# A change to a kernel

A Trainium2 kernel in raw Bass. Each change is traced through the code before it is run; then its result is given, and at the end why.

## The inputs

From the reference program:

~~~python
kernel_name = 'mk_decoder_postln_d4_seqx_r8_b645d0'
~~~

The reference program's inputs, by name, type and shape:

~~~text
x: float32 [4, 512, 128]
ctx_1024: float32 [4, 154, 128]
mask_BxSxS2_ik1: int32 [4, 512, 154]
mask_Bx1xSxS2_bk1: bool [4, 1, 512, 154]
L0_attn_Wq: float32 [128, 128]
L0_attn_bq: float32 [128]
L0_attn_Wk: float32 [128, 128]
L0_attn_bk: float32 [128]
L0_attn_Wv: float32 [128, 128]
L0_attn_bv: float32 [128]
L0_attn_Wo: float32 [128, 128]
L0_attn_bo: float32 [128]
L0_xattn_Wq: float32 [128, 128]
L0_xattn_bq: float32 [128]
L0_xattn_Wk: float32 [128, 128]
L0_xattn_bk: float32 [128]
L0_xattn_Wv: float32 [128, 128]
L0_xattn_bv: float32 [128]
L0_xattn_gamma: float32 [128]
L0_xattn_beta: float32 [128]
L0_ffn_w1_w: float32 [512, 128]
L0_ffn_w1_s: float32 [512]
L0_ffn_w2_w: float32 [512, 128]
L0_ffn_w2_s: float32 [512]
L0_ffn_h1_w: float32 [512, 512]
L0_ffn_h1_s: float32 [512]
L0_ffn_h2_w: float32 [512, 512]
L0_ffn_h2_s: float32 [512]
L0_ffn_w3_w: float32 [128, 512]
L0_ffn_w3_s: float32 [128]
L1_attn_W_in: float32 [128, 512]
L1_attn_conv_w: float32 [256, 4]
L1_attn_conv_b: float32 [256]
L1_attn_W_x: float32 [256, 40]
L1_attn_W_dt: float32 [8, 256]
L1_attn_b_dt: float32 [256]
L1_attn_A_log: float32 [256, 16]
L1_attn_D: float32 [256]
L1_attn_W_out: float32 [256, 128]
L1_xattn_Wq: float32 [128, 128]
L1_xattn_bq: float32 [128]
L1_xattn_Wk: float32 [128, 128]
L1_xattn_bk: float32 [128]
L1_xattn_Wv: float32 [128, 128]
L1_xattn_bv: float32 [128]
L1_xattn_Wo: float32 [128, 128]
L1_xattn_bo: float32 [128]
L1_ffn_w_q: float32 [128, 512]
L1_ffn_w_k: float32 [128, 512]
L1_ffn_w_gate: float32 [128, 64]
L1_ffn_value_experts: float32 [8, 8, 128, 64]
L1_ffn_output_experts: float32 [8, 8, 64, 128]
L2_attn_w_q: float32 [128, 1024]
L2_attn_w_kv: float32 [128, 1024]
L2_attn_w_o: float32 [1024, 128]
L2_attn_k_weights: float32 [1, 16, 1, 64]
L2_xattn_Wq: float32 [128, 128]
L2_xattn_bq: float32 [128]
L2_xattn_Wk: float32 [128, 128]
L2_xattn_bk: float32 [128]
L2_xattn_Wv: float32 [128, 128]
L2_xattn_bv: float32 [128]
L2_xattn_Wo: float32 [128, 128]
L2_xattn_bo: float32 [128]
L2_ffn_dw_kernel: float32 [128, 1, 3]
L2_ffn_dw_bias: float32 [128]
L2_ffn_pw_w: float32 [128, 128]
L2_ffn_pw_b: float32 [128]
L2_ffn_router_w: float32 [8, 128]
L2_ffn_router_b: float32 [8]
L2_ffn_expert_w: float32 [8, 128, 128]
L2_ffn_expert_b: float32 [8, 128]
L2_ffn_out_w: float32 [128, 128]
L2_ffn_out_b: float32 [128]
L2_ffn_norm_w: float32 [128]
L2_ffn_ff_down_w: float32 [32, 128]
L2_ffn_ff_down_b: float32 [32]
L2_ffn_ff_up_w: float32 [128, 32]
L2_ffn_ff_up_b: float32 [128]
L3_attn_W_down: float32 [128, 128]
L3_attn_tokeys: float32 [16, 8, 8]
L3_attn_toqueries: float32 [16, 8, 8]
L3_attn_tovalues: float32 [16, 8, 8]
L3_attn_W_unify: float32 [128, 128]
L3_attn_b_unify: float32 [128]
L3_xattn_Wq: float32 [128, 128]
L3_xattn_Wk: float32 [128, 128]
L3_xattn_Wv: float32 [128, 128]
L3_xattn_Wo: float32 [128, 128]
L3_ffn_shared_gate: float32 [128, 352]
L3_ffn_shared_up: float32 [128, 352]
L3_ffn_shared_down: float32 [352, 128]
L3_ffn_routed_gate: float32 [7, 128, 352]
L3_ffn_routed_up: float32 [7, 128, 352]
L3_ffn_routed_down: float32 [7, 352, 128]
L3_ffn_Wr: float32 [128, 7]
L3_ffn_routing_bias: float32 [7]
~~~

## The kernel

This version passes the check below. Parts that the changes do not touch are left out, as marked.

~~~python
from contextlib import ExitStack, contextmanager
import numpy as np
import concourse.bass as bass
from concourse import mybir
F32 = mybir.dt.float32
BF16 = mybir.dt.bfloat16
I32 = mybir.dt.int32
U8 = mybir.dt.uint8
ACT = mybir.ActivationFunctionType
ALU = mybir.AluOpType
AX = mybir.AxisListType
P = 128
BATCH, SEQ, CTX, D = 4, 512, 154, 128
NT = SEQ // P
KT2 = CTX // 2
H, DH = 16, 8
PARTS = 3
TERMS = PARTS * PARTS
ROWS = TERMS * DH
TWO_ONES = float(np.array([0x3F803F80], np.uint32).view(np.float32)[0])
MASKED = -float(2 ** 40)
EPS = 1e-5
PB = 2
VW = 32
SMALL = ["wq", "wk", "wv", "wo", "bv", "bo", "bq", "bk"]
RESIDENT = {}
for _a in ("L0a", "L0x", "L1x", "L2x", "L3a", "L3x"):
    RESIDENT[_a] = [(n, 1 if n in ("bq", "bk") else D) for n in SMALL]
RESIDENT["L0a"] += [("cos", SEQ), ("sin", SEQ), ("rot", D)]
RESIDENT["L0x"] += [("gamma", D), ("beta", D)]
# ... lines 31 to 38 left out
HID = 352
HID_TILES = [(0, 128), (128, 128), (256, 96)]
EXPERTS3 = 8
STREAMED = {"L0f": [("w1", 512), ("w2", 512), ("h1", 2048), ("h2", 2048), ("w3", 512), ("s3", D),
# ... lines 43 to 45 left out
CONSTS = [("ident", P), ("desc", 8), ("half", 8), ("one", P), ("spread", 2 * P)]
def columns(groups):
    at, out = 0, {}
    for g, items in groups.items():
        for n, c in items:
            out[g, n] = (at, c)
            at += c
    return out, at
R_AT, R_N = columns({"const": CONSTS} | RESIDENT)
S_AT = {g: columns({g: items}) for g, items in STREAMED.items()}
S_N = max(n for _, n in S_AT.values())
GROUPS = ["const"] + list(RESIDENT)
B_CONSTS = [("ident", P), ("tri", P), ("triT", P), ("sel", 4 * P), ("selhe", 4 * 8 * P), ("stacked", 32)]
B_AT, B_N = columns({"b": B_CONSTS})
@contextmanager
def phase(k, *names):
    nc = k.nc
    assert len(names) <= len(k.pool), (len(names), len(k.pool))
    s = dict(zip(names, k.pool))
    with nc.Block() as block:
        yield block, s
    used = k.pool[:len(names)]
    nc.sync.sem_clear(range(used[0].num, used[-1].num + 1))
    nc.all_engine_barrier()
class Chain:
    def __init__(self, eng, sem):
        self.eng, self.sem, self.n = eng, sem, 0
    def __call__(self, ins):
        ins.then_inc(self.sem, 1)
        self.n += 1
        self.eng.wait_ge(self.sem, self.n)
def w(k, group, name, rows=P):
    at, n = R_AT[group, name]
    return k.weights[0:rows, at:at + n]
def ws(k, group, name, rows=P):
    at, n = S_AT[group][0][group, name]
    return k.stream[0:rows, at:at + n]
def wb(k, name, rows=P):
    at, n = B_AT["b", name]
    return k.bconst[0:rows, at:at + n]
def norm_vector(k, dve, chain, s, y, bias=None):
    chain(dve.tensor_tensor(k.resid[:, :, :], y, k.x[:, :, :], ALU.add))
    norm_stats(k, dve, chain, s["var_ready"], s["rstd_ready"], 1)
    for t in range(NT):
        last = dve.tensor_scalar(k.x[:, t, :], k.resid[:, t, :], k.mv[:, t, 0:1], k.rstd[:, t:t + 1],
                                 ALU.subtract, ALU.mult)
    last.then_inc(s["x_ready"], 1)
def norm_stats(k, dve, chain, var_ready, rstd_ready, n):
    for t in range(NT):
        last = dve.bn_stats(k.stats[:, t, :], k.resid[:, t, :])
    chain(last)
    for t in range(NT):
        last = dve.bn_aggr(k.mv[:, t, :], k.stats[:, t, :])
    last.then_inc(var_ready, 1)
    dve.wait_ge(rstd_ready, n)
def norm_gpsimd(k, pool, s, n=1, eps=EPS):
    pool.wait_ge(s["var_ready"], n)
    pool.tensor_scalar(k.vareps[:, :], k.mv[:, :, 1], eps, None, ALU.add).then_inc(s["eps_added"], 1)
    pool.wait_ge(s["eps_added"], n)
    pool.tensor_tensor(k.rstd[:, :], k.vareps[:, :], k.minus_half, ALU.pow).then_inc(s["rstd_ready"], 1)
def norm_tensor(k, pe, s, bank):
    pe.wait_ge(s["x_ready"], 1)
    for t in range(NT):
        last = pe.transpose(k.ps[:, bank, t * P:(t + 1) * P], k.x[:, t, :], k.ident)
    last.then_inc(s["xT_ready"], 1)
def norm_scalar(k, act, s, bank):
    act.wait_ge(s["xT_ready"], 1)
    act.copy(k.xT[:, :], k.ps[:, bank, :])
NORM_SEMS = ("var_ready", "eps_added", "rstd_ready", "x_ready", "xT_ready")
def small_attention(k, name, scale, keys, kv_rows, q_src, kv_src, biased=True, v_biased=True, masks=None,
                    scrambled=False, feed=None):
    nc, ps = k.nc, k.ps
    NK = keys // kv_rows
    self_ = keys == SEQ
    with ExitStack() as ctx:
        def sb(n, shape, dt):
            return ctx.enter_context(nc.sbuf_tensor(f"{name}_{n}", shape, dt))
        qs = sb("qs", [P, H, SEQ], BF16)
        ks = sb("ks", [P, H, keys], BF16)
        v = sb("v", [P, NK, H, VW], F32)
        z = sb("z", [P, H // 4, SEQ], F32)
        probs = sb("probs", [P, PB, NK, SEQ], F32)
        if masks:
            mask_q = sb("mask_q", [P, NT, CTX], BF16)
            mask_k = sb("mask_k", [KT2, 2, SEQ], BF16)
        with ExitStack() as inner:
            def sbi(n, shape, dt):
                return inner.enter_context(nc.sbuf_tensor(f"{name}_{n}", shape, dt))
            qf = sbi("qf", [P, SEQ], F32)
            kf = sbi("kf", [P, keys], F32)
            rq = sbi("rq", [P, SEQ], F32)
            rk = sbi("rk", [P, keys], F32)
            qp = sbi("qp", [P, PARTS, SEQ], BF16)
            kp = sbi("kp", [P, PARTS, keys], BF16)
            if masks:
                wide_q = sbi("raw_q", [P, masks[0].shape[2]], I32)
                wide_k = sbi("raw_k", [KT2, masks[1].shape[2]], I32)
                raw_q, raw_k = wide_q[:, :], wide_k[:, :]
                if masks[0].shape[2] != NT * CTX:
                    raw_q, raw_k = raw_q.bitcast(U8), raw_k.bitcast(U8)
                raw_q = raw_q.rearrange("p (t k) -> p t k", t=NT)
                raw_k = raw_k.rearrange("p (t q) -> p t q", t=2)
            if feed:
                feed(k, sbi)
            with phase(k, "chain", "q_proj", "k_proj", "v_proj", "q_sb", "k_sb", "q_parts", "k_parts", "q_stacked",
                       "k_stacked", "q_turned", "k_turned", "cleared",
                       "ones", "masks_in", "source", "rot") as (block, s):
                @block.tensor
                def _(pe):
                    if name == "L0a":
                        pe.matmul(ps[:, 7, :], w(k, name, "rot"), k.xT[:, :], start=True, stop=True).then_inc(s["rot"], 1)
                        pe.wait_ge(s["source"], 1)
                    if name == "L3a":
                        pe.matmul(ps[:, 7, :], w(k, name, "down"), k.xT[:, :], start=True, stop=True).then_inc(s["rot"], 1)
                        pe.wait_ge(s["source"], 1)
                    pe.matmul(ps[:, 0, :], w(k, name, "wq"), q_src[:, :], start=True, stop=True).then_inc(s["q_proj"], 1)
                    pe.matmul(ps[:, 1, 0:keys], w(k, name, "wk"), kv_src[:, :], start=True, stop=True
                              ).then_inc(s["k_proj"], 1)
                    for t in range(NK):
                        last = pe.matmul(ps[0:kv_rows, 2, t * D:(t + 1) * D], kv_src[:, t * kv_rows:(t + 1) * kv_rows],
                                         w(k, name, "wv"), start=True, stop=True)
                    last.then_inc(s["v_proj"], 1)
                @block.scalar
                def _(act):
                    if name == "L3a":
                        act.wait_ge(s["rot"], 1)
                        act.copy(k.src[:, :], ps[:, 7, :]).then_inc(s["source"], 1)
                    act.wait_ge(s["q_proj"], 1)
                    qin, qout = ps[:, 0, :], qf[:, :]
                    if scrambled:
                        qin = ps[:, 0, :].rearrange("p (hi lo) -> p lo hi", lo=16)
                        qout = qf[:, :].rearrange("p (lo hi) -> p lo hi", lo=16)
                    act.activation(qout, qin, ACT.Identity, bias=w(k, name, "bq") if biased else 0.0
                                   ).then_inc(s["q_sb"], 1)
                    act.wait_ge(s["k_proj"], 1)
                    act.activation(kf[:, :], ps[:, 1, 0:keys], ACT.Identity, bias=w(k, name, "bk") if biased else 0.0
                                   ).then_inc(s["k_sb"], 1)
                @block.vector
                def _(dve):
                    chain = Chain(dve, s["chain"])
                    if name == "L0a":
                        chain(dve.tensor_tensor(rq[:, :], k.xT[:, :], w(k, name, "cos"), ALU.mult))
                        dve.wait_ge(s["rot"], 1)
                        chain(dve.tensor_tensor(qf[:, :], ps[:, 7, :], w(k, name, "sin"), ALU.mult))
                        dve.tensor_tensor(k.src[:, :], rq[:, :], qf[:, :], ALU.add).then_inc(s["source"], 1)
                        dve.wait_ge(s["source"], 1)
                    chain(dve.memset(v[:, :, :, :], 0.0))
                    dve.memset(v[0:kv_rows, :, :, DH:DH + 1], 1.0)
                    for full, rest, parts, ready, done in ((qf, rq, qp, s["q_sb"], s["q_parts"]),
                                                           (kf, rk, kp, s["k_sb"], s["k_parts"])):
                        dve.wait_ge(ready, 1)
                        chain(dve.tensor_copy(parts[:, 0, :], full[:, :]))
                        chain(dve.tensor_tensor(rest[:, :], full[:, :], parts[:, 0, :], ALU.subtract))
                        chain(dve.tensor_copy(parts[:, 1, :], rest[:, :]))
                        dve.tensor_tensor(parts[:, 2, :], rest[:, :], parts[:, 1, :], ALU.subtract).then_inc(done, 1)
                    if kv_rows < P:
                        dve.memset(probs[64:P, :, :, :], 0.0)
                    dve.wait_ge(s["v_proj"], 1)
                    for t in range(NK):
                        out = v[0:kv_rows, t, :, 0:DH]
                        pv = ps[0:kv_rows, 2, t * D:(t + 1) * D].rearrange("p (h d) -> p h d", h=H)
                        if v_biased:
                            dve.tensor_tensor(out, pv, w(k, name, "bv", kv_rows).rearrange("p (h d) -> p h d", h=H),
                                              ALU.add)
                        else:
                            dve.tensor_copy(out, pv)
                    if masks:
                        dve.wait_ge(s["masks_in"], 32)
                        dve.tensor_scalar(mask_q[:, :, :], raw_q, 0.0, MASKED, masks[2], ALU.mult)
                        dve.tensor_scalar(mask_k[:, :, :], raw_k, 0.0, MASKED, masks[2], ALU.mult)
                @block.gpsimd
                def _(pool):
                    pool.memset(qs[64:P, :, :].rearrange("p h t -> p (h t)").bitcast(F32), 0.0).then_inc(s["cleared"], 1)
                    pool.memset(ks[64:P, :, :].rearrange("p h t -> p (h t)").bitcast(F32), TWO_ONES
                                ).then_inc(s["ones"], 1)
                @block.sync
                def _(sp):
                    if masks:
                        sp.dma_start(wide_q[:, :], masks[0][bass.ds(k.b, 1)].rearrange("o p k -> p (o k)")
                                     ).then_inc(s["masks_in"], 16)
                        sp.dma_start(wide_k[:, :], masks[1][bass.ds(k.b, 1)].rearrange("o p q -> p (o q)")
                                     ).then_inc(s["masks_in"], 16)
                    N = PARTS * DH
                    sp.wait_ge(s["q_parts"], 1)
                    for p in range(PARTS):
                        sp.dma_start(qs[DH * p:DH * (p + 1), :, :], qp[:, p, :]).then_inc(s["q_stacked"], 16)
                    sp.wait_ge(s["k_parts"], 1)
                    for p in range(PARTS):
                        sp.dma_start(ks[DH * p:DH * (p + 1), :, :], kp[:, p, :]).then_inc(s["k_stacked"], 16)
                    sp.wait_ge(s["q_stacked"], 16 * PARTS)
                    sp.wait_ge(s["cleared"], 1)
                    for to, at, n in ((N, DH, 2 * DH), (N + 2 * DH, 0, DH), (2 * N, 2 * DH, DH), (2 * N + DH, 0, 2 * DH)):
                        sp.dma_start(qs[to:to + n, :, :], qs[at:at + n, :, :]).then_inc(s["q_turned"], 16)
                    sp.wait_ge(s["k_stacked"], 16 * PARTS)
                    sp.wait_ge(s["ones"], 1)
                    for to in (N, 2 * N):
                        sp.dma_start(ks[to:to + N, :, :], ks[0:N, :, :]).then_inc(s["k_turned"], 16)
                    sp.wait_ge(s["q_turned"], 16 * 4)
                    sp.wait_ge(s["k_turned"], 16 * 2)
        attend(k, name, scale, keys, kv_rows, NK, self_, qs, ks, v, z, probs,
               (mask_q, mask_k) if masks else None, sb)
        small_output(k, name, z, scrambled, sb, biased=name not in ("L3x",))
def attend(k, name, scale, keys, kv_rows, NK, self_, qs, ks, v, z, probs, masks, sb):
    nc, ps = k.nc, k.ps
    G = 4
    LOOK = 6
    UNITS = NT if self_ else 2
    PER = NT // UNITS
    RING = 3
    MT_BANK, ST_BANK, Z_BANK = 3, 4, 6
    negmax = sb("negmax", [P, NT, H], F32)
    rest = sb("rest", [P, H // G, NT, G], F32)
    mparts = sb("mparts", [P, H // G, NT, PARTS, G], BF16)
    mt = sb("mt", [PARTS * G, H // G, SEQ], BF16)
    mt_ps = ps[:, MT_BANK, :].bitcast(BF16)
    with phase(k, "chain", "scores", "maxed", "split", "mt_ready", "mt_sb", "mt_row", "scoresT", "exped", "head_done",
               "z_out") as (block, s):
        @block.tensor
        def _(pe):
            def scores(h, qt):
                i, t = h * UNITS + qt // PER, qt % PER
                if t == 0 and i >= RING:
                    pe.wait_ge(s["maxed"], i - RING + 1)
                out = ps[:, i % RING, 256 * t:256 * t + keys]
                last = pe.matmul(out, qs[:, h, qt * P:(qt + 1) * P], ks[:, h, :], start=True, stop=not masks)
                if masks:
                    last = pe.matmul(out, wb(k, "ident"), masks[0][:, qt, :], start=False, stop=True)
                if t == PER - 1:
                    last.then_inc(s["scores"], 1)
            def turn_maxima(g):
                pe.wait_ge(s["split"], g + 1)
                if g:
                    pe.wait_ge(s["mt_sb"], g)
                for t in range(NT):
                    last = pe.transpose(mt_ps[0:PARTS * G, t * P:(t + 1) * P],
                                        mparts[:, g, t, :, :].rearrange("p a b -> p (a b)"), wb(k, "ident"))
                last.then_inc(s["mt_ready"], 1)
            def scores_turned(h, t):
                if h % G == 0 and t == 0:
                    pe.wait_ge(s["mt_row"], 16 * (h // G + 1))
                i = h * NK + t
                if i >= 2:
                    pe.wait_ge(s["exped"], i - 1)
                out = ps[0:kv_rows, ST_BANK + i % 2, :]
                last = pe.matmul(out, ks[:, h, t * kv_rows:(t + 1) * kv_rows], qs[:, h, :], start=True, stop=not masks)
                if masks:
                    last = pe.matmul(out, wb(k, "ident")[0:KT2, 0:KT2], masks[1][:, t, :], start=False, stop=True)
                last.then_inc(s["scoresT"], 1)
            def weigh(h, t):
                g, o = h // G, VW * (h % G)
                pe.wait_ge(s["exped"], h * NK + t + 1)
                if h % G == 0 and t == 0 and g >= 2:
                    pe.wait_ge(s["z_out"], g - 1)
                last = pe.matmul(ps[o:o + VW, Z_BANK + g % 2, :], v[:, t, h, :], probs[:, h % PB, t, :],
                                 start=t == 0, stop=t == NK - 1, tile_position=(0, o))
                if t == NK - 1:
                    last.then_inc(s["head_done"], 1)
            for step in range(-LOOK, H + 1):
                if (step + LOOK) % G == 0 and 0 < step + LOOK <= H:
                    turn_maxima((step + LOOK) // G - 1)
                for t in range(NT):
                    if step + LOOK < H:
                        scores(step + LOOK, t)
                    if 0 <= step < H and t < NK:
                        scores_turned(step, t)
                    if 0 <= step - 1 < H and t < NK:
                        weigh(step - 1, t)
        @block.vector
        def _(dve):
            chain = Chain(dve, s["chain"])
            def maxima(h):
                for u in range(UNITS):
                    i = h * UNITS + u
                    dve.wait_ge(s["scores"], i + 1)
                    if self_:
                        src, out = ps[:, i % RING, 0:keys], negmax[:, u, h:h + 1]
                    else:
                        src = ps[:, i % RING, :].rearrange("p (t k) -> p t k", t=2)[:, :, 0:keys]
                        out = negmax[:, 2 * u:2 * u + 2, h]
                    dve.tensor_reduce(out, src, AX.X, ALU.max, negate=True).then_inc(s["maxed"], 1)
            def split(g):
                m = negmax[:, :, g * G:(g + 1) * G]
                dve.wait_ge(s["maxed"], (g + 1) * G * UNITS)
                chain(dve.tensor_copy(mparts[:, g, :, 0, :], m))
                chain(dve.tensor_tensor(rest[:, g], m, mparts[:, g, :, 0, :], ALU.subtract))
                chain(dve.tensor_copy(mparts[:, g, :, 1, :], rest[:, g]))
                dve.tensor_tensor(mparts[:, g, :, 2, :], rest[:, g], mparts[:, g, :, 1, :], ALU.subtract
                                  ).then_inc(s["split"], 1)
            for h in range(H):
                maxima(h)
                if h % G == G - 1:
                    split(h // G)
        @block.scalar
        def _(act):
            def copy_out(g):
                act.wait_ge(s["head_done"], (g + 1) * G)
                act.copy(z[:, g, :], ps[:, Z_BANK + g % 2, :]).then_inc(s["z_out"], 1)
            for step in range(-LOOK, H):
                if (step + LOOK) % G == 0 and 0 < step + LOOK <= H:
                    g = (step + LOOK) // G - 1
                    act.wait_ge(s["mt_ready"], g + 1)
                    act.copy(mt[:, g, :], mt_ps[0:PARTS * G, 0:SEQ]).then_inc(s["mt_sb"], 1)
                if step >= 0:
                    for t in range(NK):
                        i = step * NK + t
                        if step >= PB and t == 0:
                            act.wait_ge(s["head_done"], step - PB + 1)
                        act.wait_ge(s["scoresT"], i + 1)
                        act.activation(probs[0:kv_rows, step % PB, t, :], ps[0:kv_rows, ST_BANK + i % 2, :], ACT.Exp,
                                       scale=scale).then_inc(s["exped"], 1)
                if step >= 2 and (step - 1) % G == G - 1:
                    copy_out((step - 1) // G)
            copy_out(H // G - 1)
        @block.sync
        def _(sp):
            for g in range(H // G):
                sp.wait_ge(s["mt_sb"], g + 1)
                sp.dma_start(qs[ROWS:ROWS + PARTS, g * G:(g + 1) * G, :], mt[:, g, :]).then_inc(s["mt_row"], 16)
def small_output(k, name, z, scrambled, sb, biased):
    nc, ps = k.nc, k.ps
    inv = sb("inv", [P, NT, H, 1], F32)
    zn = sb("zn", [P, NT, H, DH], F32)
    znT = sb("znT", [P, SEQ], F32)
    dec = sb("dec", [P, NT, D], F32)
    with phase(k, "chain", "z_ready", "zn_ready", "znT_ready", "znT_sb", "y_ready", *NORM_SEMS) as (block, s):
        @block.vector
        def _(dve):
            chain = Chain(dve, s["chain"])
            for t in range(NT):
                dve.wait_ge(s["z_ready"], t + 1)
                zq = ps[:, t, :].rearrange("p (h e) -> p h e", e=VW)
                chain(dve.reciprocal(inv[:, t, :, :], zq[:, :, DH:DH + 1]))
                dve.tensor_tensor(zn[:, t, :, :], zq[:, :, 0:DH], inv[:, t, :, :].to_broadcast([P, H, DH]), ALU.mult
                                  ).then_inc(s["zn_ready"], 1)
            if not scrambled:
                dve.wait_ge(s["y_ready"], 1)
                norm_vector(k, dve, chain, s, ps[:, 5, :].rearrange("p (t d) -> p t d", t=NT))
                return
            dve.wait_ge(s["zn_ready"], NT)
            for a in range(4):
                for b in range(4):
                    src = zn[32 * a:32 * a + 32, :, b::4, :].rearrange("p j t d -> p t j d")
                    out = dec[32 * b:32 * b + 32, :, :].rearrange("p t (j a d) -> p t j a d", j=4, a=4)[:, :, :, a, :]
                    last = dve.tensor_copy(out, src)
            chain(last)
            chain(dve.tensor_tensor(k.resid[:, :, :], dec[:, :, :], k.x[:, :, :], ALU.add))
            norm_stats(k, dve, chain, s["var_ready"], s["rstd_ready"], 1)
            for t in range(NT):
                last = dve.tensor_scalar(dec[:, t, :], k.resid[:, t, :], k.mv[:, t, 0:1], k.rstd[:, t:t + 1],
                                         ALU.subtract, ALU.mult)
            chain(last)
            gamma = w(k, name, "gamma").unsqueeze(1).to_broadcast([P, NT, D])
            beta = w(k, name, "beta").unsqueeze(1).to_broadcast([P, NT, D])
            chain(dve.tensor_tensor(zn[:, :, :, :].rearrange("p t h d -> p t (h d)"), dec[:, :, :], gamma, ALU.mult))
            chain(dve.tensor_tensor(dec[:, :, :], zn[:, :, :, :].rearrange("p t h d -> p t (h d)"), beta, ALU.add))
            chain(dve.tensor_tensor(k.resid[:, :, :], dec[:, :, :], k.x[:, :, :], ALU.add))
            norm_stats(k, dve, chain, s["var_ready"], s["rstd_ready"], 2)
            for t in range(NT):
                last = dve.tensor_scalar(k.x[:, t, :], k.resid[:, t, :], k.mv[:, t, 0:1], k.rstd[:, t:t + 1],
                                         ALU.subtract, ALU.mult)
            last.then_inc(s["x_ready"], 1)
        @block.gpsimd
        def _(pool):
            norm_gpsimd(k, pool, s)
            if scrambled:
                norm_gpsimd(k, pool, s, 2)
# ... lines 412 to 432 left out
        def _(act):
            if not scrambled:
                act.wait_ge(s["znT_ready"], 1)
                act.copy(znT[:, :], ps[:, 4, :]).then_inc(s["znT_sb"], 1)
            norm_scalar(k, act, s, 6)
def gated_ffn(k, stream_loaded):
    nc, ps = k.nc, k.ps
    M = 4
# ... lines 441 to 444 left out
    with ExitStack() as ctx:
        a = ctx.enter_context(nc.sbuf_tensor("ffn_a", [P, M, SEQ], F32))
        g = ctx.enter_context(nc.sbuf_tensor("ffn_g", [P, M, SEQ], F32))
        y = ctx.enter_context(nc.sbuf_tensor("ffn_y", [P, NT, D], F32))
# ... lines 449 to 494 left out
            def _(dve):
                chain = Chain(dve, s["chain"])
                for m in range(M):
                    dve.wait_ge(s["silu_ready"], m + 1)
                    dve.scalar_tensor_tensor(out=a[:, m, :], in0=ps[:, 2 * (m % 2) + 1, :],
                                             scalar=ws(k, name, "s2")[:, m:m + 1], in1=g[:, m, :],
                                             op0=ALU.mult, op1=ALU.mult).then_inc(s["prod_ready"], 1)
                dve.wait_ge(s["y_ready"], 1)
                chain(dve.tensor_tensor(y[:, :, :], ps[:, 0, :].rearrange("p (t d) -> p t d", t=NT),
                                        ws(k, name, "s3").unsqueeze(1).to_broadcast([P, NT, D]), ALU.mult))
                norm_vector(k, dve, chain, s, y[:, :, :])
            @block.gpsimd
            def _(pool):
                norm_gpsimd(k, pool, s)
def mamba(k, next_stream):
    nc, ps = k.nc, k.ps
    name, J, N, R = "L1m", 2, 16, 8
    TAPS = 4
# ... lines 513 to 516 left out
    with ExitStack() as ctx:
        def sb(n, shape, dt=F32):
            return ctx.enter_context(nc.sbuf_tensor(f"mamba_{n}", shape, dt))
# ... lines 520 to 526 left out
        with ExitStack() as inner:
            def sbi(n, shape):
                return inner.enter_context(nc.sbuf_tensor(f"mamba_{n}", shape, F32))
# ... lines 530 to 540 left out
                def _(sp):
                    next_stream(sp)
# ... lines 543 to 578 left out
                def _(pool):
                    pool.memset(xpad[:, :, 0:TAPS - 1], 0.0).then_inc(s["padded"], 1)
# ... lines 581 to 619 left out
        RING = 6
        BC_BANKS = (0, 2, 6)
        AHEAD = len(BC_BANKS)
# ... lines 623 to 632 left out
                def spread(n):
                    if n >= AHEAD:
                        pe.wait_ge(s["b_sb"], n - AHEAD + 1)
                        pe.wait_ge(s["hc_ready"], J * (n - AHEAD + 1))
                    for c in range(2):
                        rows3 = PARTS * 2 * N
                        last = pe.matmul(ps[:, BC_BANKS[n % AHEAD] + c, :],
                                         wb(k, "stacked", rows3)[:, c * N + n:c * N + n + 1].to_broadcast([rows3, P]),
                                         bc[:, :], start=True, stop=True)
                    last.then_inc(s["bc_ready"], 1)
# ... lines 643 to 673 left out
            def _(pool):
                for n in range(N):
                    pool.wait_ge(s["b_sb"], n + 1)
                    for j in range(J):
                        i = J * n + j
                        if i >= RING:
                            pool.wait_ge(s["scanned"], i - RING + 1)
                        pool.tensor_tensor(dbu[:, i % RING, :], du[:, j, :], bsb[:, n % AHEAD, :], ALU.mult
                                           ).then_inc(s["dbu_ready"], 1)
                norm_gpsimd(k, pool, s)
# ... lines 684 to 686 left out
                def scan(i):
                    dve.wait_ge(s["da_ready"], i + 1)
                    dve.wait_ge(s["dbu_ready"], i + 1)
                    if i >= RING:
                        dve.wait_ge(s["hc_ready"], i - RING + 1)
                    dve.tensor_tensor_scan(out=hs[:, i % RING, :], data0=da[:, i % RING, :], data1=dbu[:, i % RING, :],
                                           initial=0.0, op0=ALU.mult, op1=ALU.add).then_inc(s["scanned"], 1)
# ... lines 694 to 710 left out
WD = 64
def wide_attend(k, name, heads, scale, qT, kT, v, zT, sb, gateT=None):
    nc, ps = k.nc, k.ps
    G, LOOK = 4, 6
    PAIRS = heads // 2
# ... lines 716 to 725 left out
    SPREAD, TURNED, OUT = 2, (4, 5), (6, 7)
    EARLY = LOOK * NT
    def scores_bank(i):
        return (0, 1, *OUT)[i % 4] if i < EARLY else i % 2
    with phase(k, "chain", "scores", "maxed", "split", "mt_ready", "mt_sb", "scoresT", "exped", "head_done",
               "z_out", "sums_sb", "sums_in", "inverted", "spread", "z_done") as (block, s):
        @block.tensor
        def _(pe):
            def scores(h, qt):
                i = h * NT + qt
                back = 4 if i < EARLY + 2 else 2
                if i >= back:
                    pe.wait_ge(s["maxed"], i - back + 1)
                n = (qt + 1) * P
                pe.matmul(ps[:, scores_bank(i), 0:n], qT[:, h // 2, qt * P:n], kT[:, h, 0:n],
                          start=True, stop=True)
                pe.matmul(ps[:, scores_bank(i), qt * P:n], wb(k, "ident"), wb(k, "tri"), start=False, stop=True,
                          skip_group_check=True).then_inc(s["scores"], 1)
            def turn_maxima(g):
                pe.wait_ge(s["split"], g + 1)
                if g:
                    pe.wait_ge(s["mt_sb"], g)
                for t in range(NT):
                    last = pe.transpose(mt_ps[0:PARTS * G, t * P:(t + 1) * P],
                                        mparts[:, g, t, :, :].rearrange("p a b -> p (a b)"), wb(k, "ident"))
                last.then_inc(s["mt_ready"], 1)
# ... lines 752 to 765 left out
            def weigh(h, t):
                o = WD * (h % 2)
                pe.wait_ge(s["exped"], h * NT + t + 1)
                if t == 0 and h < 2:
                    pe.wait_ge(s["maxed"], EARLY)
                elif t == 0:
                    pe.wait_ge(s["z_out"], h - 1)
                last = pe.matmul(ps[:, OUT[h % 2], t * P:], v[:, t, h // 2, o:o + 2 * WD], probs[:, h % 2, t, t * P:],
                                 start=t == 0, stop=t == NT - 1, skip_group_check=True)
                if t == NT - 1:
                    last.then_inc(s["head_done"], 1)
            def spread_inverse(r):
                pe.wait_ge(s["inverted"], r // 2 + 1)
                if r:
                    pe.wait_ge(s["z_done"], r)
                pe.matmul(ps[:, SPREAD, :], spread[:, r % 2, :], sums[:, r // 2 % 2, :], start=True, stop=True
                          ).then_inc(s["spread"], 1)
            for step in range(-LOOK, heads + 5):
                if (step + LOOK) % G == 0 and 0 < step + LOOK <= heads:
                    turn_maxima((step + LOOK) // G - 1)
                for t in range(NT):
                    if step + LOOK < heads:
                        scores(step + LOOK, t)
                    if 0 <= step < heads:
                        scores_turned(step, t)
# ... lines 791 to 797 left out
        def _(sp):
            for h in range(heads):
                sp.wait_ge(s["sums_sb"], h + 1)
                row = WD * (1 - h % 2)
                if h >= 2 * G and h % G == 0:
                    sp.wait_ge(s["z_done"], (h // G - 1) * 2)
                sp.dma_start(sums[h % G:h % G + 1, h // G % 2, :], sumrow[row:row + 1, :]
                             ).then_inc(s["sums_in"], 16)
                sp.wait_ge(s["sums_in"], 16 * (h + 1))
        @block.vector
        def _(dve):
            chain = Chain(dve, s["chain"])
            def maxima(h):
                for qt in range(NT):
                    i = h * NT + qt
                    dve.wait_ge(s["scores"], i + 1)
                    dve.tensor_reduce(negmax[:, qt, h:h + 1], ps[:, scores_bank(i), 0:(qt + 1) * P], AX.X,
                                      ALU.max, negate=True).then_inc(s["maxed"], 1)
            def split(g):
                m = negmax[:, :, g * G:(g + 1) * G]
                dve.wait_ge(s["maxed"], (g + 1) * G * NT)
                chain(dve.tensor_copy(mparts[:, g, :, 0, :], m))
                chain(dve.tensor_tensor(rest[:, g], m, mparts[:, g, :, 0, :], ALU.subtract))
                chain(dve.tensor_copy(mparts[:, g, :, 1, :], rest[:, g]))
                dve.tensor_tensor(mparts[:, g, :, 2, :], rest[:, g], mparts[:, g, :, 1, :], ALU.subtract
                                  ).then_inc(s["split"], 1)
            def invert(g, q):
                if q == 0:
                    dve.wait_ge(s["sums_in"], 16 * G * (g + 1))
                at = slice(q * P, (q + 1) * P)
                last = dve.reciprocal(sums[:, g % 2, at], sums[:, g % 2, at])
                if gateT is not None:
                    chain(last)
                    last = dve.tensor_tensor(sums[:, g % 2, at], sums[:, g % 2, at], gateT[:, g, at], ALU.mult)
                if q == NT - 1:
                    last.then_inc(s["inverted"], 1)
                else:
                    chain(last)
            def normalize(r):
                dve.wait_ge(s["spread"], r + 1)
                dve.wait_ge(s["z_out"], 2 * r + 2)
                dve.tensor_tensor(zT[:, r, :], zT[:, r, :], ps[:, SPREAD, :], ALU.mult).then_inc(s["z_done"], 1)
            for step in range(-LOOK, heads + 6):
                h = step + LOOK
                if h < heads:
                    maxima(h)
# ... lines 844 to 853 left out
        def _(act):
            def copy_out(h):
                o = WD * (h % 2)
                act.wait_ge(s["head_done"], h + 1)
                if h >= 2:
                    act.wait_ge(s["sums_in"], 16 * (h - 1))
                act.copy(sumrow[WD - o:WD - o + 1, :], ps[WD - o:WD - o + 1, OUT[h % 2], :]
                         ).then_inc(s["sums_sb"], 1)
                act.wait_ge(s["sums_sb"], h + 1)
                act.copy(zT[o:o + WD, h // 2, :], ps[o:o + WD, OUT[h % 2], :]).then_inc(s["z_out"], 1)
            for step in range(-LOOK, heads + 1):
                if (step + LOOK) % G == 0 and 0 < step + LOOK <= heads:
                    g = (step + LOOK) // G - 1
                    act.wait_ge(s["mt_ready"], g + 1)
                    if g >= 2:
# ... lines 869 to 881 left out
def top_one(k, dve, chain, values, key, best, picked, E):
    S4 = list(values.shape)
    chain(dve.tensor_reduce(best, values, AX.X, ALU.max))
    bc = lambda a: a.to_broadcast(S4)
    chain(dve.tensor_tensor(key, values, bc(best), ALU.is_equal))
    desc = w(k, "const", "desc")[:, 0:E].unsqueeze(1).to_broadcast([P, S4[1], E])
    chain(dve.tensor_tensor(key, key, desc, ALU.mult))
    return key
def expert_attention(k, stream_loaded):
    nc, ps = k.nc, k.ps
    name, HE, E = "L1g", 8, 8
    PAIRS = HE // 2
# ... lines 894 to 896 left out
    with ExitStack() as ctx:
        def sb(n, shape, dt=F32):
            return ctx.enter_context(nc.sbuf_tensor(f"moa_{n}", shape, dt))
# ... lines 900 to 903 left out
        with ExitStack() as inner:
            def sbi(n, shape, dt=F32):
                return inner.enter_context(nc.sbuf_tensor(f"moa_{n}", shape, dt))
# ... lines 907 to 914 left out
            with phase(k, "chain", "qk", "qk_sb", "logits", "gates", "picked", "values", "chosen", "gate",
                       "gateT_ready", "gateT_sb") as (block, s):
                @block.tensor
                def _(pe):
# ... lines 919 to 922 left out
                    for m in range(2 * PAIRS):
                        if m >= 2:
                            pe.wait_ge(s["qk_sb"], m - 1)
                        wt = w(k, name, "wq" if m % 2 == 0 else "wk")
                        pe.matmul(ps[:, m % 2, :], wt[:, m // 2 * P:(m // 2 + 1) * P], k.xT[:, :], start=True, stop=True
                                  ).then_inc(s["qk"], 1)
# ... lines 929 to 944 left out
                def _(act):
# ... lines 946 to 948 left out
                    for m in range(2 * PAIRS):
                        act.wait_ge(s["qk"], m + 1)
                        if m % 2 == 0:
                            act.copy(qT[:, m // 2, :], ps[:, 0, :]).then_inc(s["qk_sb"], 1)
                        else:
                            act.copy(kT[0:WD, m - 1, :], ps[0:WD, 1, :])
                            act.copy(kT[WD:P, m, :], ps[WD:P, 1, :]).then_inc(s["qk_sb"], 1)
# ... lines 956 to 958 left out
                def _(pool):
                    pool.memset(kT[WD:P, 0::2, :], 0.0)
                    pool.memset(kT[0:WD, 1::2, :], 0.0)
                @block.vector
                def _(dve):
# ... lines 964 to 973 left out
                    for e in range(E):
                        for t in range(NT):
# ... lines 976 to 980 left out
                            if e:
                                mask = picked[:, t, :, e:e + 1].rearrange("p (r j) o -> p r j o", j=2)
                                last = dve.copy_predicated(heads_of(t, 0, PAIRS), mask.to_broadcast([P, PAIRS, 2, WD]),
                                                           got)
                            else:
                                last = dve.tensor_copy(heads_of(t, 0, PAIRS), got)
                            last.then_inc(s["chosen"], 1)
# ... lines 988 to 992 left out
            wide_attend(k, "L1g", HE, WD ** -0.5, qT, kT, v, zT, gateT=gateT, sb=
                        lambda n, sh, dt: inner.enter_context(nc.sbuf_tensor(f"moa_{n}", sh, dt)))
        pT = sb("pT", [HE * E, SEQ], BF16)
        RING = 4
# ... lines 997 to 1006 left out
                def spread(i):
                    if i >= 2:
                        pe.wait_ge(s["masked"], i - 1)
                    pe.matmul(ps[:, 2 + i % 2, :], wb(k, "selhe", HE * E)[:, i * P:(i + 1) * P], pT[:, :],
                              start=True, stop=True).then_inc(s["spread"], 1)
# ... lines 1012 to 1022 left out
            def _(act):
                act.wait_ge(s["pT_ready"], 1)
                act.copy(pT[:, :], pT_ps[0:HE * E, 0:SEQ]).then_inc(s["pT_sb"], 1)
                norm_scalar(k, act, s, 0)
            @block.gpsimd
            def _(pool):
                norm_gpsimd(k, pool, s)
            @block.vector
            def _(dve):
                chain = Chain(dve, s["chain"])
                for i in range(PAIRS * E):
                    dve.wait_ge(s["spread"], i + 1)
                    if i >= RING:
                        dve.wait_ge(s["used"], i - RING + 1)
                    dve.tensor_tensor(xm[:, i % RING, :], zT[:, i // E, :], ps[:, 2 + i % 2, :], ALU.mult
                                      ).then_inc(s["masked"], 1)
                dve.wait_ge(s["used"], PAIRS * E)
                norm_vector(k, dve, chain, s, ps[:, 4:8, 0:D])
def shared_kv_attention(k):
    nc, ps = k.nc, k.ps
    name, HW = "L2a", 16
    PAIRS = HW // 2
    with ExitStack() as ctx:
        def sb(n, shape, dt=F32):
            return ctx.enter_context(nc.sbuf_tensor(f"skv_{n}", shape, dt))
        zT = sb("zT", [P, PAIRS, SEQ])
        with ExitStack() as inner:
            def sbi(n, shape, dt=F32):
                return inner.enter_context(nc.sbuf_tensor(f"skv_{n}", shape, dt))
# ... lines 1052 to 1057 left out
                def _(pool):
                    pool.memset(kT[WD:P, 0::2, :], 0.0)
                    pool.memset(kT[0:WD, 1::2, :], 0.0)
# ... lines 1061 to 1078 left out
                def _(act):
                    for m in range(PAIRS):
                        act.wait_ge(s["q_ready"], m + 1)
                        act.copy(qT[:, m, :], ps[:, m % 2, :]).then_inc(s["q_sb"], 1)
# ... lines 1083 to 1097 left out
            wide_attend(k, name, HW, D ** -0.5, qT, kT, v, zT,
                        lambda n, sh, dt: inner.enter_context(nc.sbuf_tensor(f"skv_{n}", sh, dt)))
# ... lines 1100 to 1102 left out
            def _(pe):
                for r in range(PAIRS):
                    for t in range(NT):
                        last = pe.matmul(ps[:, 4 + t, 0:D], zT[:, r, t * P:(t + 1) * P], wo[:, r, :], start=r == 0,
                                         stop=r == PAIRS - 1)
                last.then_inc(s["y_ready"], 1)
                norm_tensor(k, pe, s, 2)
            @block.scalar
            def _(act):
                norm_scalar(k, act, s, 2)
            @block.gpsimd
            def _(pool):
                norm_gpsimd(k, pool, s)
            @block.vector
            def _(dve):
                chain = Chain(dve, s["chain"])
                dve.wait_ge(s["y_ready"], 1)
                norm_vector(k, dve, chain, s, ps[:, 4:8, 0:D])
def top_two(k, dve, chain, vals, E, b):
    S3 = [P, NT, E]
    top_one(k, dve, chain, vals, b.key[:, :, 0:E], b.best[:, :, :], None, E)
    chain(dve.tensor_reduce(b.kmax[:, :, :], b.key[:, :, 0:E], AX.X, ALU.max))
    chain(dve.tensor_tensor(b.first[:, :, 0:E], b.key[:, :, 0:E], b.kmax[:, :, :].to_broadcast(S3), ALU.is_equal))
    chain(dve.scalar_tensor_tensor(out=b.rest[:, :, 0:E], in0=b.first[:, :, 0:E], scalar=-1e30, in1=vals,
                                   op0=ALU.mult, op1=ALU.add))
    top_one(k, dve, chain, b.rest[:, :, 0:E], b.key[:, :, 0:E], b.second[:, :, :], None, E)
    chain(dve.tensor_reduce(b.kmax[:, :, :], b.key[:, :, 0:E], AX.X, ALU.max))
    chain(dve.tensor_tensor(b.next[:, :, 0:E], b.key[:, :, 0:E], b.kmax[:, :, :].to_broadcast(S3), ALU.is_equal))
class RouterBuffers:
    def __init__(self, sb):
        def wide(n):
            return sb(n, [P, NT, 8])
        def one(n):
            return sb(n, [P, NT, 1])
        self.vals, self.key, self.first, self.next, self.rest = (
            wide("vals"), wide("key"), wide("first"), wide("next"), wide("rest"))
        self.best, self.second, self.kmax, self.e2, self.w1, self.w2 = (
            one("best"), one("second"), one("kmax"), one("e2"), one("w1"), one("w2"))
def conv_experts(k, next_stream):
    nc, ps = k.nc, k.ps
    name, E, TAPS, HID2, RMS_EPS = "L2f", 8, 3, 32, 1e-6
    W = lambda n, r=P: w(k, name, n, r)
    bc = lambda n, c=D: W(n).unsqueeze(1).to_broadcast([P, NT, c])
    with ExitStack() as ctx:
        def sb(n, shape, dt=F32):
            return ctx.enter_context(nc.sbuf_tensor(f"conv_{n}", shape, dt))
# ... lines 1149 to 1164 left out
        with phase(k, "chain", "conv_done", "pw_ready", "pw_sb", "x1T_done", "turned", "logits", "x1_sb", "e_in", "e_out", "ye_in",
                   "ye_out", "comb_ready") as (block, s):
            @block.sync
            def _(sp):
                next_stream(sp)
# ... lines 1170 to 1188 left out
            def _(act):
                act.wait_ge(s["pw_ready"], 1)
                act.activation(pw[:, :], ps[:, 0, :], ACT.Silu, bias=W("pwb")).then_inc(s["pw_sb"], 1)
                act.wait_ge(s["turned"], 1)
                act.copy(x1[:, :, :], tok(1))
                for i in range(2 * NT):
                    act.wait_ge(s["ye_in"], i + 1)
                    act.activation(yb[:, i // 2, i % 2, :], yb[:, i // 2, i % 2, :], ACT.Silu).then_inc(s["ye_out"], 1)
                act.wait_ge(s["e_out"], 1)
                act.activation(b.e2[:, :, :], b.e2[:, :, :], ACT.Exp).then_inc(s["x1_sb"], 1)
            @block.vector
            def _(dve):
# ... lines 1201 to 1227 left out
                for e in range(E):
                    for t in range(NT):
                        if e == 0:
                            dve.wait_ge(s["ye_out"], 2 * t + 2)
                            last = dve.tensor_scalar(comb[:, t, :], ye[:, t, e, :], rw[:, t, e:e + 1], None, ALU.mult)
                        else:
                            last = dve.scalar_tensor_tensor(out=comb[:, t, :], in0=ye[:, t, e, :], scalar=rw[:, t, e:e + 1],
                                                            in1=comb[:, t, :], op0=ALU.mult, op1=ALU.add)
# ... lines 1236 to 1259 left out
            def _(act):
                act.wait_ge(s["turned"], 1)
                act.copy(combT[:, :], ps[:, 0, :]).then_inc(s["turned_sb"], 1)
                act.wait_ge(s["hT_ready"], 1)
                act.copy(hT[:, :], ps[:, 2, :]).then_inc(s["hT_sb"], 1)
                act.wait_ge(s["down_ready"], 1)
                act.activation(g[:, :], ps[0:HID2, 3, :], ACT.Gelu, bias=W("downb", HID2)).then_inc(s["g_ready"], 1)
                norm_scalar(k, act, s, 5)
            @block.gpsimd
            def _(pool):
                pool.wait_ge(s["ms_ready"], 1)
                pool.tensor_scalar(k.vareps[:, :], b.e2[:, :, 0], 1.0 / D, RMS_EPS, ALU.mult, ALU.add).then_inc(s["ms_eps"], 1)
                pool.wait_ge(s["ms_eps"], 1)
                pool.tensor_tensor(k.rstd[:, :], k.vareps[:, :], k.minus_half, ALU.pow).then_inc(s["rms_ready"], 1)
                norm_gpsimd(k, pool, s)
# ... lines 1275 to 1292 left out
def mix(dve, chain, b, rw, E):
    S3 = [P, NT, E]
    chain(dve.tensor_tensor(b.first[:, :, 0:E], b.first[:, :, 0:E], b.w1[:, :, :].to_broadcast(S3), ALU.mult))
    chain(dve.tensor_tensor(b.next[:, :, 0:E], b.next[:, :, 0:E], b.w2[:, :, :].to_broadcast(S3), ALU.mult))
    chain(dve.tensor_tensor(rw, b.first[:, :, 0:E], b.next[:, :, 0:E], ALU.add))
def routed_ffn(k, stream_loaded):
# ... lines 1299 to 1304 left out
    HT = len(HID_TILES)
    with ExitStack() as ctx:
        def sb(n, shape, dt=F32):
            return ctx.enter_context(nc.sbuf_tensor(f"rffn_{n}", shape, dt))
# ... lines 1309 to 1313 left out
        with phase(k, "chain", "logits", "scaled", "probs", "up_ready", "silu_ready", "hid_ready", "down_ready", "added",
# ... lines 1315 to 1322 left out
                def gate_up(e):
                    for t, (a0, nr) in enumerate(HID_TILES):
                        i = e * HT + t
                        if i >= 2:
                            pe.wait_ge(s["hid_ready"], i - 1)
                        bk = 2 * (i % 2)
                        pe.matmul(ps[0:nr, bk, :], gate[:, e, a0:a0 + nr], k.xT[:, :], start=True, stop=True)
                        pe.matmul(ps[0:nr, bk + 1, :], up[:, e, a0:a0 + nr], k.xT[:, :], start=True, stop=True
                                  ).then_inc(s["up_ready"], 1)
# ... lines 1332 to 1345 left out
            def _(act):
                act.wait_ge(s["scaled"], 1)
                act.activation(b.vals[:, :, 0:E], b.vals[:, :, 0:E], ACT.Sigmoid).then_inc(s["probs"], 1)
                for e in range(EXPERTS3):
                    for t, (a0, nr) in enumerate(HID_TILES):
                        i = e * HT + t
                        act.wait_ge(s["up_ready"], i + 1)
                        if i >= 2:
                            act.wait_ge(s["hid_ready"], i - 1)
                        act.activation(sg[0:nr, i % 2, :], ps[0:nr, 2 * (i % 2), :], ACT.Silu).then_inc(s["silu_ready"], 1)
                norm_scalar(k, act, s, 7)
            @block.gpsimd
            def _(pool):
                norm_gpsimd(k, pool, s)
            @block.vector
            def _(dve):
                chain = Chain(dve, s["chain"])
                S3 = [P, NT, E]
                def route():
                    top_two(k, dve, chain, b.vals[:, :, 0:E], E, b)
                    chain(dve.tensor_tensor(b.e2[:, :, :], b.best[:, :, :], b.second[:, :, :], ALU.add))
                    chain(dve.reciprocal(b.e2[:, :, :], b.e2[:, :, :]))
                    chain(dve.tensor_tensor(b.w1[:, :, :], b.best[:, :, :], b.e2[:, :, :], ALU.mult))
                    chain(dve.tensor_tensor(b.w2[:, :, :], b.second[:, :, :], b.e2[:, :, :], ALU.mult))
                    chain(dve.memset(rw[:, :, 0:1], 1.0))
                    mix(dve, chain, b, rw[:, :, 1:EXPERTS3], E)
                def add(e):
                    dve.wait_ge(s["down_ready"], e + 1)
                    for t in range(NT):
                        y = ps[:, 4 + e % 2, t * D:(t + 1) * D]
                        if e == 0:
                            last = dve.tensor_scalar(acc[:, t, :], y, rw[:, t, 0:1], None, ALU.mult)
                        else:
                            last = dve.scalar_tensor_tensor(out=acc[:, t, :], in0=y, scalar=rw[:, t, e:e + 1],
                                                            in1=acc[:, t, :], op0=ALU.mult, op1=ALU.add)
                    last.then_inc(s["added"], 1)
                    dve.wait_ge(s["added"], e + 1)
# ... lines 1383 to 1400 left out
UPTO = 12
class Kernel:
    pass
def build(nc, xin, xTin, ctxT, m1q, m1k, m3q, m3k, wres, wstr0, wstr1, wstr3, bc, out):
    k = Kernel()
    k.nc = nc
    with ExitStack() as ctx:
        def sb(n, shape, dt=F32):
            return ctx.enter_context(nc.sbuf_tensor(n, shape, dt))
# ... lines 1410 to 1421 left out
        k.ps = ctx.enter_context(nc.psum_tensor("ps", [P, 8, 512], F32))
        k.ident = w(k, "const", "ident")
        k.minus_half = w(k, "const", "half")[:, 0:NT]
        loaded = {g: ctx.enter_context(nc.semaphore(f"loaded_{g}")) for g in GROUPS}
        bloaded = ctx.enter_context(nc.semaphore("bloaded"))
        stream_loaded = ctx.enter_context(nc.semaphore("stream_loaded"))
        stored = ctx.enter_context(nc.semaphore("stored"))
        k.pool = [ctx.enter_context(nc.semaphore(f"stage_{i}")) for i in range(18)]
        with nc.Block() as block:
            @block.sync
            def _(sp):
                sp.dma_start(k.bconst[:, :], bc[:, :]).then_inc(bloaded, 16)
                for g in GROUPS:
                    a = min(R_AT[x][0] for x in R_AT if x[0] == g)
                    z = max(sum(R_AT[x]) for x in R_AT if x[0] == g)
                    sp.dma_start(k.weights[:, a:z], wres[:, a:z]).then_inc(loaded[g], 16)
                for g in GROUPS:
                    sp.wait_ge(loaded[g], 16)
                sp.wait_ge(bloaded, 16)
        def stream_in(sp, src):
            sp.sem_clear(stream_loaded)
            sp.dma_start(k.stream[:, 0:src.shape[1]], src[:, :]).then_inc(stream_loaded, 16)
# ... lines 1444 to 1447 left out
                def _(sp):
                    sp.dma_start(k.x[:, :, :], xin[bass.ds(b, 1)].rearrange("o (t p) d -> p (o t) d", p=P)
                                 ).then_inc(s["x_in"], 16)
                    sp.dma_start(k.xT[:, :], xTin[bass.ds(b, 1)].rearrange("o p t -> p (o t)")).then_inc(s["x_in"], 16)
                    sp.dma_start(k.ctxT[:, :], ctxT[bass.ds(b, 1)].rearrange("o p t -> p (o t)")).then_inc(s["x_in"], 16)
                    stream_in(sp, wstr0)
                    sp.wait_ge(s["x_in"], 48)
# ... lines 1455 to 1474 left out
                def _(sp):
                    sp.dma_start(out[bass.ds(b, 1)].rearrange("o (t p) d -> p (o t) d", p=P), k.x[:, :, :]
                                 ).then_inc(s["x_out"], 16)
                    sp.wait_ge(s["x_out"], 16)
START = 0
def block_diagonal(m):
    h, i, j = m.shape
    out = np.zeros((h, j, h, i), m.dtype)
    for n in range(h):
        out[n, :, n, :] = m[n].T
    return out.reshape(h * j, h * i)
def by_dim(m):
    return m.reshape(m.shape[0], H, DH).transpose(0, 2, 1).reshape(m.shape[0], H * DH)
def rows(v):
    return np.broadcast_to(v.reshape(1, -1), (P, v.size))
def tiles(m):
    return m.reshape(-1, P, m.shape[1]).transpose(1, 0, 2).reshape(P, -1)
def pack(at, n, blocks):
    out = np.zeros((P, n), np.float32)
    for key, m in blocks.items():
        c, cols = at[key]
        assert m.ndim == 2 and m.shape[1] == cols and m.shape[0] <= P, (key, m.shape, cols)
        out[:m.shape[0], c:c + cols] = m
    return out
def lay_out(i):
    B = {}
    col = lambda v: v.reshape(-1, 1)
    for a, key, t in (("L0a", "L0_attn_", True), ("L0x", "L0_xattn_", True), ("L1x", "L1_xattn_", True),
                      ("L2x", "L2_xattn_", True), ("L3x", "L3_xattn_", True)):
        g = lambda n: (i[key + n].T if t else i[key + n])
        B[a, "wq"], B[a, "wk"], B[a, "wv"] = by_dim(g("Wq")), by_dim(g("Wk")), g("Wv")
        if key + "Wo" in i:
# ... lines 1507 to 1538 left out
    def put(n, m):
        at, c = B_AT["b", n]
        out[:m.shape[0], at:at + c] = m
# ... lines 1542 to 1585 left out
def by_query(m):
    m = m.reshape(BATCH, NT, P, CTX).transpose(0, 2, 1, 3).reshape(BATCH, P, NT * CTX)
    return np.ascontiguousarray(m).view(np.int32)
def by_key(m):
    m = m.reshape(BATCH, SEQ, 2, KT2).transpose(0, 3, 2, 1).reshape(BATCH, KT2, 2 * SEQ)
    return np.ascontiguousarray(m).view(np.int32)
def kernel(**inputs):
# ... lines 1593 to 1605 left out
    aps = [nc.dram_tensor(n, a.shape, mybir.dt.from_np(a.dtype), kind="ExternalInput").ap() for n, a in arrays.items()]
    out = nc.dram_tensor("out_dram", (BATCH, SEQ, D), F32, kind="ExternalOutput").ap()
# ... lines 1608 to 1610 left out
def lay_out_streamed(i, g):
    at, n = S_AT[g]
    B = {}
    if g == "L0f":
        more_layout(i, B)
        B = {x: v for x, v in B.items() if x in at}
    elif g == "L1e":
        B[g, "value"] = i["L1_ffn_value_experts"].transpose(2, 0, 1, 3).reshape(P, 4096)
        B[g, "output"] = i["L1_ffn_output_experts"].reshape(8, 4, P, D).transpose(2, 0, 1, 3).reshape(P, 4096)
    else:
        for name, a, b in (("gate", "L3_ffn_shared_gate", "L3_ffn_routed_gate"), ("up", "L3_ffn_shared_up", "L3_ffn_routed_up")):
            B[g, name] = np.concatenate([i[a][None], i[b]]).transpose(1, 0, 2).reshape(P, -1)
# ... lines 1623 to 1629 left out
~~~

## The check

Each version is built for the chip and then run in the instruction-level simulator with its race detector on. The run must end, and the outputs must be finite and agree with the reference within bounds. A version can fail by a data race, a semaphore race, a deadlock, NaN or inf, wrong values, a read of memory that it has not written, or a refusal by the build. The simulator fills memory that was never written with NaN and refuses most reads of bytes that still belong to an earlier tile.

## Change 1, to the kernel above

~~~diff
--- before.py
+++ after.py
@@ -248,7 +248,7 @@
 def attend(k, name, scale, keys, kv_rows, NK, self_, qs, ks, v, z, probs, masks, sb):
     nc, ps = k.nc, k.ps
     G = 4
-    LOOK = 6
+    LOOK = 6 if self_ else 8
     UNITS = NT if self_ else 2
     PER = NT // UNITS
     RING = 3
~~~

### Trace

1. One hunk, in `attend`: `LOOK = 6` becomes `LOOK = 6 if self_ else 8`. Self attention (L0a, L3a) keeps 6. Cross attention (`keys` = 154, `NK` = 2, `UNITS` = 2, `PER` = 2) gets 8. No tile or shape changes. What moves is when `scores` (banks 0-2), `turn_maxima` (bank 3), the `mt` copy and the row DMA (`mt_sb`, `mt_row`) fall relative to `scores_turned`, `weigh` and `Exp`.

2. Loop ranges. PE runs `range(-8, 17)` and ACT runs `range(-8, 16)`. `scores(step + 8)` covers heads 0 at step -8 to 15 at step 7, then stops by `step + LOOK < H`. `turn_maxima` runs for g = 0, 1, 2, 3 at steps -4, 0, 4, 8, and ACT's copies use the same steps. All four groups are served, so nothing is skipped.

3. Does the scores ring still hold? `i = h*2 + qt//2`, and the wait is `maxed >= i - 2` before bank `i % 3`. For i = 3 it needs maxed 1, for i = 16 it needs 14, for i = 31 it needs 29. The vector queue waits only for `scores` and its own counters, so it always advances. Each 154-column half at 256*t stays within 512. Closed.

4. Is there a deadlock? PE at step 0 waits `split >= 2`, which needs heads 0-7, issued through step -1. It then waits `mt_sb >= 1`, raised by ACT at step -4. At step 4 it needs `mt_sb >= 2`, raised at the start of ACT step 0. At step 8 it needs `mt_sb >= 3` from ACT step 4, which follows Exp of heads 0-3. ACT step 3 needs `head_done >= 2`, and `weigh(1)` was issued at PE step 2. ACT's `copy_out(0)` at step 4 needs `head_done >= 4`, supplied by `weigh(3)` in PE step 4. The last copy, g = 3 at ACT step 8, needs only PE's transpose in step 8. No cycle.

5. Do the row writes into `qs[ROWS:ROWS + PARTS, ...]` overtake the scores reading zeros there? DMA g follows `mt_sb`, which follows `mt_ready` from transposes that wait for `split >= g + 1`, hence for all scores of heads 4g..4g+3. Other heads occupy other columns. Closed by that wait chain.

6. Does `mt_row` still identify one DMA? The sync queue runs `sp.wait_ge(s["mt_sb"], g + 1)` and then the DMA with `.then_inc(s["mt_row"], 16)`. It never waits for `mt_row` itself. The reader is `pe.wait_ge(s["mt_row"], 16 * (h // G + 1))` at h = 0, 4, 8, 12.

7. With LOOK 6: turn 0 at step -2; PE waits `mt_row >= 16` at step 0; turn 1 only at step 2. DMA 1 needs `mt_sb >= 2`, hence turn 1, hence PE past the wait for 16. Likewise 32 is waited for at step 4 and turn 2 comes at step 6. At most one DMA was in flight per wait.

8. With LOOK 8: in PE step 0 `turn_maxima(1)` stands before the `for t` loop, so before `scores_turned(0, 0)` and its wait for 16. Turn 1 raises `mt_ready` to 2. ACT at step 0 copies g = 1 first, before any Exp, and raises `mt_sb` to 2. Sync then issues DMA 1. None of these links needs DMA 0 to have completed. So DMA 0 and DMA 1 can both be in flight while PE waits for `mt_row >= 16`.

9. Could queue order rescue this? The Trainium skill's page "DMA: Bandwidth & Descriptors" states that completion is not FIFO per issuing engine, and that two DMAs in flight sharing a semaphore can let an intermediate wait pass on the later one's early increments. Value 16 can therefore mix increments of DMA 0 and DMA 1. The same happens at step 4 (32, DMAs 1 and 2) and step 8 (48, DMAs 2 and 3). Only the final 64 is unambiguous. Time between steps -4 and 0 makes it likely that DMA 0 landed, but that is timing and not an order.

10. Other places: `probs` is guarded by `head_done >= step - 1`, the Z bank by `z_out`, and the bank 3 refill by `mt_sb >= g`; their counts do not depend on LOOK. The body of `scores_turned` relevant here is printed.

11. Weighing: deadlock, space and ring reuse close. The remaining fault is structural: the `mt_row` wait for 16 can be met by increments of two unordered DMAs. A data race on the `qs` rows is its consequence, while the ambiguous wait is met first. The forecast is a semaphore race, in the first cross attention, L0x.

Verdict before the run: it fails with a semaphore race (chance of passing: 8 in 100).

### Result

The version failed with a semaphore race.

~~~text
SemaphoreRace: SP (I-1679) increments semaphore 121:stage_6 from 16 to 32 and is not ordered after PE (I-1291)'s wait for it >= 16, which can be met by SP (I-1677) (incremented it to 16) and also by this update: on hardware the wait may pass after either.
~~~

## Trying a fix

Steps 8 and 9 found it: I-1291 is PE's `mt_row` wait for 16, I-1677 and I-1679 are row DMAs 0 and 1 on stage_6. Each later DMA must follow its predecessor's completion. Waiting in the sync queue orders all four and keeps `LOOK` at 8.

~~~diff
--- before.py
+++ after.py
@@ -361,4 +361,6 @@
             for g in range(H // G):
                 sp.wait_ge(s["mt_sb"], g + 1)
+                if g:
+                    sp.wait_ge(s["mt_row"], 16 * g)
                 sp.dma_start(qs[ROWS:ROWS + PARTS, g * G:(g + 1) * G, :], mt[:, g, :]).then_inc(s["mt_row"], 16)
 def small_output(k, name, z, scrambled, sb, biased):
~~~

DMA g now starts only after `mt_row` has reached 16*g, so its increments come after all those that PE's wait counts, also at 32 and 48. The sync queue waits only for DMAs it has already issued, so no cycle arises. Each `mt` group has its own slot, and no space is added. The remaining risk is a fault elsewhere that the first message hid; the ring and bank waits printed in `attend` all hold with `LOOK` at 8. Chance of passing: 93 in 100.

The patched version passed the check.

The run confirms the patch, though not on a chip. It cures the fault: each row DMA now waits for the one before. The overlap of row DMAs is given up; `LOOK` stays at 8. "Each later DMA must follow its predecessor's completion" is too strong: following PE's wait would also do. A semaphore per group would keep the overlap, as `attend` names 11 of the pool's 18.

## Why change 1 failed

An increment that a wait did not count is safe when it is ordered after the wait, or after the increments that the wait counted. Before the change the first held: the next group's transposes stood after PE's wait.

The Trainium skill's page "DMA: Bandwidth & Descriptors" gives the reason. By its HWDGE rule, outer dims of 3 and 12 likely give k = 3, so each DMA posts 13 at once, and 26 passes 16. PE could then read unlanded `qs` rows on a chip: not run.

The trace in hindsight. The forecast was right. Steps 7 and 8 decided it, and they hold. Step 11's "in the first cross attention, L0x" is a guess, since the calling order is not printed and the message names no layer. The pairs at steps 4 and 8 of the loop follow from the same arithmetic but are not named by the message. The data race in step 11 is not reported. The deadlock answers of step 4 agree with the patched version, which ran to its end with `LOOK` at 8; the stop at the race had not proved them.

To carry over. When a lookahead constant changes and several DMAs count on one semaphore, place each wait against the instruction that releases the next DMA. With `G = 4` the release moves ahead of the wait once `LOOK` is at least 8, two groups; at 8 both stand in the same step, the release first.
